# A change to a kernel

A Trainium2 kernel in raw Bass. Each change is traced through the code before it is run; then its result is given, and at the end why.

## The inputs

The reference program's inputs, by name, type and shape:

~~~text
x: float32 [4, 64, 64, 1024]
L0_conv_w_in: float32 [8, 64]
L0_conv_w_qk: float32 [1024, 512]
L0_conv_w_out: float32 [64, 8]
L0_conv_rel_bias: float32 [32, 8]
L1_conv_W: float32 [1024, 1024]
L1_conv_b: float32 [1024]
L1_conv_threshold: float32 []
~~~

## The kernel

This version passes the check below. Parts that the changes do not touch are left out, as marked.

~~~python
from contextlib import ExitStack
import numpy as np
import concourse.bass as bass
from concourse import mybir
F32 = mybir.dt.float32
F16 = mybir.dt.float16
ALU = mybir.AluOpType
ACT = mybir.ActivationFunctionType
AX = mybir.AxisListType
P = 128
NB, NC, NF, T = 4, 64, 64, 1024
NH = 8
TB = T // P
TOK = NC * NF
NT = TOK // P
GROUP = 32
BUCKETS = 32
CH = 512
NCH = TOK // CH
CB = NH * NF // P
EPS = 1e-5
SCALE = float(NF) ** -0.5
WQK_UP, W_UP = 64.0, 256.0
BAND = 3 * P
MROW, BROW, KROWS = 64, 96, 112
PVW = 2 * NF + 1
INW = P + 2 * NH
MUSES = 2 * TB + 1
POOL_J = (3, 6)
DVE_J = tuple(j for j in range(T // P) if j not in POOL_J)
ENGINES = 5
# ... lines 32 to 43 left out
    base = np.zeros((P, T), np.float16)
# ... lines 45 to 73 left out
def build(nc, x, w_in, w_qk, w_out, rel_bias, W, bvec, thr, C, out):
    ctx = ExitStack()
    with ctx:
        def sb(name, shape, dt):
            return ctx.enter_context(nc.sbuf_tensor(name, shape, dt))
        def sem(name):
            return ctx.enter_context(nc.semaphore(name))
        wqk_d = nc.dram_tensor("wqk_split", (NH, P, 2 * CB * P), F16, kind="Internal").ap()
        w_d = nc.dram_tensor("w_split", (P, 2 * TB * T), F16, kind="Internal").ap()
        dvec_d = nc.dram_tensor("bias_vectors", (NH, 2, 2, 512), F16, kind="Internal").ap()
        xT = sb("xT", [P, TB, TOK], F32)
        xrT = sb("xrT", [P, TB, NH * NF], F32)
        rev = sb("rev", [P, P], F16)
        gavg = sb("gavg", [P, P], F32)
        idin = sb("idin", [P, INW], F32)
        ident = idin[:, 0:P]
# ... lines 90 to 109 left out
        AREA = 17408
        area = sb("area", [P, AREA], F32)
        used = [0]
        def start_layout():
            used[0] = 0
        def view(words, dt=F32):
            a = area[:, used[0]:used[0] + words]
            used[0] += words
            assert used[0] <= AREA, used[0]
            return a.bitcast(F16) if dt == F16 else a
        start_layout()
        xld = [view(4 * T).rearrange("p (u t) -> p u t", u=4) for _ in range(2)]
        start_layout()
        view(4 * T)
        ld_w = [view(T) for _ in range(2)]
        wT_hi = view(TB * T // 2, F16).rearrange("p (k e) -> p k e", k=TB)
        wT_lo = view(TB * T // 2, F16).rearrange("p (k e) -> p k e", k=TB)
        bstage = view(2 * 2 * 512 // 2, F16).rearrange("p (s l k) -> p s l k", s=2, l=2)
        bucket_sb = view(1024)
        side_sb = view(2 * P)
        rb_sb = view(NH)
        ones = view(P)
        winrep = view(NH)
        woutrep = view(NC)
        parity = view(2)
        fmask = view(16)
        hilo = view(2)
        side_v = [view(NH) for _ in range(2)]
        side_h = [view(NH // 2, F16) for _ in range(2)]
        side_l = [view(NH) for _ in range(2)]
        side_x = [view(NH) for _ in range(2)]
        start_layout()
        xr_hi = view(CB * T // 2, F16).rearrange("p (k t) -> p k t", k=CB)
        xr_lo = view(CB * T // 2, F16).rearrange("p (k t) -> p k t", k=CB)
        QA = [view(T // 2, F16) for _ in range(2)]
        KA = [view(T // 2, F16) for _ in range(2)]
        QB = [view(T // 2, F16) for _ in range(2)]
        KB = [view(T // 2, F16) for _ in range(2)]
        wq = [view(2 * CB * P // 2, F16).rearrange("p (l k d) -> p l k d", l=2, k=CB) for _ in range(2)]
        V = [view(TB * (PVW + 1) // 2, F16).rearrange("p (k v) -> p k v", k=TB) for _ in range(2)]
        D = [view(2 * BAND // 2, F16).rearrange("p (l w) -> p l w", l=2) for _ in range(2)]
        DM = [view(BAND // 2, F16) for _ in range(2)]
        P32 = [view(T) for _ in range(2)]
        Phi = [view(T // 2, F16) for _ in range(2)]
        Plo = [view(T // 2, F16) for _ in range(2)]
        off = view(TB * NH).rearrange("p (k h) -> p k h", k=TB)
# ... lines 156 to 160 left out
        GH, GL = [], []
        for _ in range(2):
            for part in (GH, GL):
                part.append(view(TB * CH // 2, F16).rearrange("p (k n) -> p k n", k=TB))
        WH = view(TB * T // 2, F16).rearrange("p (k e) -> p k e", k=TB)
        WL = view(TB * T // 2, F16).rearrange("p (k e) -> p k e", k=TB)
# ... lines 167 to 170 left out
        Y = [view(CH) for _ in range(2)]
        ps = ctx.enter_context(nc.psum_tensor("ps", [P, 8, CH], F32))
        def bank(k):
            return ps[:, k, :]
        def inblock(u, k):
            return ps[:, 3 * (u % 2) + k // 3, (k % 3) * INW:(k % 3 + 1) * INW]
        def inparts(u, a, z):
            two = ps[:, 3 * (u % 2):3 * (u % 2) + 2, 0:3 * INW].rearrange("p b (q v) -> p b q v", q=3)[:, :, :, a:z]
            one = ps[:, 3 * (u % 2) + 2, 0:2 * INW].rearrange("p (q v) -> p q v", q=2)[:, :, a:z]
            return two, one
        def otile(i, a, b):
            return ps[:, 5 + i // 3, (i % 3) * PVW + a:(i % 3) * PVW + b]
        phase = sem("phase")
        carrier = sem("wait_carrier")
        st_done, sum_done = sem("statistics_done"), sem("sums_done")
        ld = sem("ld")
        ldw = [sem(f"ldw{s}") for s in range(2)]
        su_pe, su_act, su_dve, su_st = sem("su_pe"), sem("su_act"), sem("su_dve"), sem("su_st")
        chain = sem("chain")
        xl = [sem(f"x_loaded{s}") for s in range(2)]
        xt_done = sem("xT_written")
        tile_done = sem("tiles_projected")
        mom_rdy, gm_rdy, var_rdy, sq_rdy, gn_rdy = (sem(n) for n in ("moments", "group_means", "variance", "root", "norm_ready"))
        xn_rdy, xt_bank, xh_rdy, xlo_rdy = (sem(n) for n in ("xr_normalised", "xr_transposed", "xr_head", "xr_rest"))
        kc_ld = sem("krow_loaded")
        off_rdy = sem("offsets_ready")
        init_v = sem("ones_columns")
        wq_ld = [sem(f"wqk_loaded{s}") for s in range(2)]
        d_ld = [sem(f"band_loaded{s}") for s in range(2)]
# ... lines 200 to 208 left out
        g_rdy, gh_rdy, gl_rdy, mm_rdy, gate_rdy = (sem(n) for n in ("g_ready", "g_head", "g_rest", "product_ready", "gate_ready"))
# ... lines 210 to 212 left out
        def alone(eng):
            eng.sem_inc(carrier, 1)
        def end_phase_sp(sp, done):
            sp.sem_inc(phase, 1)
            sp.wait_ge(phase, ENGINES * done)
            alone(sp)
        def end_phase(eng, done):
            alone(eng)
            eng.drain().then_inc(phase, 1)
            eng.wait_ge(phase, ENGINES * done)
            alone(eng)
        PH = 4
        def num(b, h):
            return b * NH + h[0] * 2 + h[1]
        def half_num(b, h):
            return b * (NH // 2) + h[0] + h[1] // 2
        def par(h):
            return h[1] % 2
        PROJ = {0: 0, 2: 1}
        SLOTS = {6 + k: k for k in range(MUSES - 1)}
        SLOTS[23] = MUSES - 1
        def mbank(h, u):
            return bank(3 + (par(h) + u) % 2)
        TURNS = [0, 1, 2, 3, 4, 5, 6, 7, None, 8, 9, 10, 11, 12, 13, 14, 15, None]
        def turn_bank(i):
            return bank(TURNS.index(i) % 3)
        def wait_turn(eng, prev, cur, b, i):
            q = TURNS.index(i) - 3
            if TURNS[q] is None:
                q -= 3
            if q < 0 and prev is None:
                return
            eng.wait_ge(e_done, num(b, cur if q >= 0 else prev) * 2 * TB + TURNS[q] + 1)
        def wait_rest(eng, b, h, j):
            if j in POOL_J:
                eng.wait_ge(lo_pool, num(b, h) * len(POOL_J) + POOL_J.index(j) + 1)
            else:
                eng.wait_ge(lo_done, num(b, h) * len(DVE_J) + DVE_J.index(j) + 1)
        def x1_columns(k, g, half):
            return xT[:, k, half * (TOK // 2):(half + 1) * (TOK // 2)].rearrange(
                "p (q i n) -> p q i n", q=4, i=4)[:, :, bass.ds(g, 1), :].rearrange("p q i n -> p q (i n)")
        def band(j, half):
            a, z = max(P * (j - 1), CH * half), min(P * (j + 2), CH * (half + 1))
            return (a - CH * half, z - CH * half, a - P * (j - 1)) if a < z else None
        def hankel(src):
            return bass.AP(tensor=src.tensor, offset=src.offset, ap=[[1, P], *[list(d) for d in list(src.ap)[1:]]])
        block = ctx.enter_context(nc.Block())
        @block.sync
        def _(sp):
            for dst, src in ((ident[:, :], C["ident"]), (rev[:, :], C["rev"]), (gavg[:, :], C["gavg"]),
                             (ones, C["ones"]), (parity, C["parity"]), (fmask, C["fmask"]),
                             (basemask[:, :], C["basemask"]), (mxmask[:, :, :].rearrange("p a b -> p (a b)"), C["mxmask"]),
                             (bucket_sb[0:BUCKETS, :], C["bucket"]), (side_sb[0:BUCKETS, :], C["side"]),
                             (hilo, C["hilo"]), (rb_sb[0:BUCKETS, :], rel_bias)):
                sp.dma_start(dst, src).then_inc(ld, 16)
            with nc.allow_non_contiguous_dma(reason="a few thousand words of small weights"):
                w_in_t = w_in.rearrange("h c -> c h")
                w_out_t = w_out.rearrange("c h -> h c")
                for q in range(2):
                    sp.dma_start(winrep[q:P:2, :], w_in_t).then_inc(ld, 16)
                for h in range(NH):
                    sp.dma_start(woutrep[16 * h:16 * h + 16, :],
                                 w_out_t[h:h + 1, :].to_broadcast((16, NC))).then_inc(ld, 16)
                sp.dma_start(bcol[:, :], bvec.rearrange("(k p) -> p k", p=P)).then_inc(ld, 16)
                sp.dma_start(thrc[:, :], thr.rearrange("(a k) -> a k", a=1).to_broadcast((P, 1))).then_inc(ld, 16)
            def load_x(b, g2, s):
                sp.dma_start(xld[s], x.rearrange("b (p i) t -> b p i t", i=NT)[
                    bass.ds(b, 1), :, bass.ds(g2 * 8 + 4 * s, 4), :].rearrange("a p i t -> (a p) i t")).then_inc(xl[s], 16)
            load_x(0, 0, 0)
            for n in range(2 * TB):
                if n >= 2:
                    sp.wait_ge(su_pe, n - 1)
                if n < TB:
                    sp.dma_start(ld_w[n % 2][:, 0:NH * NF], w_qk[n * P:(n + 1) * P, :]).then_inc(ldw[n % 2], 16)
                else:
                    sp.dma_start(ld_w[n % 2], W[(n - TB) * P:(n - TB + 1) * P, :]).then_inc(ldw[n % 2], 16)
                if n == TB:
                    sp.wait_ge(su_dve, 2 * TB)
                    for h in range(NH):
                        for l, part in enumerate((wT_hi, wT_lo)):
                            sp.dma_start(wqk_d[h, :, l * CB * P:(l + 1) * CB * P].rearrange("p (k d) -> p k d", k=CB),
                                         part[:, 0:CB, h * P:(h + 1) * P]).then_inc(su_st, 16)
            sp.wait_ge(su_dve, 4 * TB + 1)
            for l, part in enumerate((wT_hi, wT_lo)):
                sp.dma_start(w_d[:, l * TB * T:(l + 1) * TB * T], part.rearrange("p k e -> p (k e)")).then_inc(su_st, 16)
            sp.dma_start(dvec_d.rearrange("h s l k -> h (s l k)"),
                         bstage[0:NH].rearrange("p s l k -> p (s l k)")).then_inc(su_st, 16)
            sp.wait_ge(su_st, 16 * (2 * NH + 3))
            for s in range(2):
                sp.sem_inc(stored[s], 16)
            end_phase_sp(sp, 1)
            def batch(b, more):
                load_x(b, 0, 1)
                with sp.Fori(0, NCH // 2 - 1) as g2:
                    for s in range(2):
                        sp.wait_ge(tile_done, b * NT + g2 * 8 + 4 * s + 12)
                        load_x(b, g2 + 1, s)
                end_phase_sp(sp, b * PH + 2)
                for s in range(2):
                    sp.dma_start(KA[s][MROW:KROWS, :], C["krow"]).then_inc(kc_ld, 16)
                def load_head(h, waits):
                    n, s = num(b, h), par(h)
                    hd = h[0] * 2 + h[1]
                    if waits:
                        sp.wait_ge(pj_rdy, n * 2 - 2)
                    sp.dma_start(wq[s], wqk_d[bass.ds(hd, 1), :, :]
                                 .rearrange("a p (l k d) -> (a p) l k d", l=2, k=CB)).then_inc(wq_ld[s], 16)
                    if waits:
                        sp.wait_ge(m_rdy, n * MUSES - MUSES)
                    for side in range(2):
                        src = dvec_d[bass.ds(hd, 1), side, 0:1, side * 192:side * 192 + 192]
                        sp.dma_start(DM[s][:, side * 192:side * 192 + 192].unsqueeze(1), hankel(src)).then_inc(dm_ld[s], 16)
                    if waits:
                        sp.wait_ge(s_rdy, n * 2 * TB - 2 * TB)
                    for side in range(2):
                        src = dvec_d[bass.ds(hd, 1), side, :, side * 192:side * 192 + 192]
                        sp.dma_start(D[s][:, :, side * 192:side * 192 + 192],
                                     hankel(src)).then_inc(d_ld[s], 16)
                for c in range(2):
                    load_head((0, c), False)
                with sp.Fori(0, NH // 2 - 1) as hp:
                    for c in range(2):
                        load_head((hp, 2 + c), True)
                end_phase_sp(sp, b * PH + 3)
                for l, part in enumerate((WH, WL)):
                    sp.dma_start(part.rearrange("p k e -> p (k e)"), w_d[:, l * TB * T:(l + 1) * TB * T]).then_inc(w_ld, 16)
                end_phase_sp(sp, b * PH + 4)
                ob = out.rearrange("b (p i) t -> b p i t", i=NT)
                def store(cc):
                    for e in range(TB):
                        sp.wait_ge(os_rdy, b * (NCH * TB) + cc * TB + e + 1)
                        sp.dma_start(ob[bass.ds(b, 1), :, bass.ds(cc * 4, 4), e * P:(e + 1) * P]
                                     .rearrange("a p i t -> (a p) i t"),
                                     ost[e % 2].rearrange("p (u e) -> p u e", u=4)).then_inc(stored[e % 2], 16)
                with sp.Fori(0, NCH - 1) as cc:
                    store(cc)
                if more:
                    sp.wait_ge(mm_rdy, b * (NCH * TB) + (NCH - 1) * TB)
                    load_x(b + 1, 0, 0)
                store(NCH - 1)
                for s in range(2):
                    sp.wait_ge(stored[s], b * (16 * NCH * TB // 2) + 16 * NCH * TB // 2 + 16)
                end_phase_sp(sp, b * PH + 5)
            with sp.Fori(0, NB - 1) as b:
                batch(b, True)
            batch(NB - 1, False)
        @block.tensor
        def _(pe):
            pe.wait_ge(ld, 16 * (12 + 2 + NH + 2))
            for n in range(2 * TB):
                pe.wait_ge(ldw[n % 2], 16 * (n // 2 + 1))
                if n >= 4:
                    pe.wait_ge(su_dve, 2 * (n - 4) + 2)
                for k in range(CB if n < TB else TB):
                    mm = pe.transpose(ps[:, 2 * (n % 4) + k // 4, (k % 4) * P:(k % 4 + 1) * P],
                                      ld_w[n % 2][:, k * P:(k + 1) * P], ident[:, :])
                mm.then_inc(su_pe, 1)
            pe.wait_ge(su_dve, 4 * TB)
            for s in range(2):
                pe.matmul(bank(s)[0:NH, :], rb_sb[0:BUCKETS, :], bucket_sb[0:BUCKETS, s * 512:(s + 1) * 512],
                          start=True, stop=True)
                pe.matmul(bank(2 + s)[:, 0:NH], side_sb[0:BUCKETS, s * P:(s + 1) * P], rb_sb[0:BUCKETS, :],
                          start=True, stop=True)
            pe.matmul(bank(4)[:, 0:NH], ones, winrep, start=True, stop=True).then_inc(su_pe, 1)
            end_phase(pe, 1)
            with pe.Fori(0, NB) as b:
                with pe.Fori(0, NCH // 2) as g2:
                    for s in range(2):
                        pe.wait_ge(xl[s], b * (16 * NCH // 2) + g2 * 16 + 16)
                        for u in range(4):
                            n = b * NT + g2 * 8 + 4 * s + u
                            pe.wait_ge(xt_done, n + 1)
                            for k in range(TB):
# ... lines 386 to 399 left out
                def project(h, half):
                    s = par(h)
                    out_bank = mbank(h, half)
                    pe.wait_ge(m_free, num(b, h) * MUSES + half + 1)
                    if half == 0:
                        pe.wait_ge(wq_ld[s], half_num(b, h) * 16 + 16)
                    for k in range(CB):
                        for l, (wl, xs) in enumerate(((0, xr_hi), (0, xr_lo), (1, xr_hi))):
                            mm = pe.matmul(out_bank, wq[s][:, wl, k, :], xs[:, k, half * CH:(half + 1) * CH],
                                           start=(k == 0 and l == 0), stop=(k == CB - 1 and l == 2))
                    mm.then_inc(pj_rdy, 1)
                def m_use(h, u):
                    n, s = num(b, h), par(h)
                    MB = mbank(h, u)
# ... lines 414 to 426 left out
                    else:
                        pe.wait_ge(mx_rdy, n + 1)
                        pe.transpose(MB[0:TB, 0:P], mx[:, :], ident[:, :]).then_inc(m_rdy, 1)
                def scores(prev, cur, nxt, j):
                    n, s = num(b, cur), par(cur)
# ... lines 432 to 434 left out
                    for half in range(2):
# ... lines 436 to 446 left out
                        mm.then_inc(s_rdy, 1)
                def pv(h, j, part, first=False):
                    n, s = num(b, h), par(h)
                    if part == 0:
# ... lines 451 to 478 left out
                for half in range(2):
                    pe.wait_ge(xlo_rdy, b * 2 * CB + CB * half + CB)
                    project((0, 0), half)
                for u in range(MUSES):
# ... lines 483 to 511 left out
                end_phase(pe, b * PH + 4)
                def y_transpose(cc, e, first):
                    n = b * (NCH * TB) + cc * TB + e
                    pe.wait_ge(y_rdy, n + 1)
                    if not first:
                        pe.wait_ge(os_rdy, n - 1)
                    for u in range(4):
                        mm = pe.transpose(bank(4 + e % 2)[:, u * P:(u + 1) * P], Y[e % 2][:, u * P:(u + 1) * P], ident[:, :])
                    mm.then_inc(yt_rdy, 1)
                def chunk(cc, s, first):
                    base = b * (NCH * TB) + cc * TB
                    for e in range(TB):
                        if e == 0:
                            pe.wait_ge(gl_rdy, base + TB)
                        if not (first and e < 4):
                            pe.wait_ge(gate_rdy, base + e - 3)
                        for k in range(TB):
                            for l, (wp, gp) in enumerate(((WH, GH), (WH, GL), (WL, GH))):
                                mm = pe.matmul(bank(e % 4), wp[:, k, e * P:(e + 1) * P], gp[s][:, k, :],
                                               start=(k == 0 and l == 0), stop=(k == TB - 1 and l == 2))
                        mm.then_inc(mm_rdy, 1)
                        if e >= 2:
                            y_transpose(cc, e - 2, first and e < 4)
                        elif not first:
                            y_transpose(cc - 1, e + 6, False)
                pe.wait_ge(w_ld, b * 32 + 32)
                chunk(0, 0, True)
                with pe.Fori(0, NCH // 2 - 1) as c2:
                    for c in range(2):
                        chunk(c2 * 2 + (c + 1), (c + 1) % 2, False)
                chunk(NCH - 1, 1, False)
                for e in (TB - 2, TB - 1):
                    y_transpose(NCH - 1, e, False)
                end_phase(pe, b * PH + 5)
        @block.scalar
        def _(act):
            for n in range(2 * TB):
                act.wait_ge(su_pe, n + 1)
                if n == TB:
                    act.wait_ge(su_st, 16 * 2 * NH)
                kk = CB if n < TB else TB
                src = ps[:, 2 * (n % 4):2 * (n % 4) + 2, :].rearrange("p a (k e) -> p (a k) e", k=4)[:, 0:kk, :]
                e0 = (n % TB) * P
                nc.scalar.activation(wT_hi[:, 0:kk, e0:e0 + P], src, ACT.Copy,
                                     scale=WQK_UP if n < TB else W_UP).then_inc(su_act, 1)
            act.sem_inc(sum_done, 4)
            act.sem_inc(xt_done, 2)
            end_phase(act, 1)
            with act.Fori(0, NB) as b:
                with act.Fori(0, NCH // 2) as g2:
                    for u in range(8):
                        act.wait_ge(tile_done, b * NT + g2 * 8 + u + 9)
                        two, one = inparts(u, 0, P)
                        nc.scalar.activation(xT[:, 0:6, bass.ds((g2 * 8 + u) * P, P)].rearrange("p (b q) n -> p b q n", b=2),
                                             two, ACT.Copy)
                        nc.scalar.activation(xT[:, 6:8, bass.ds((g2 * 8 + u) * P, P)], one, ACT.Copy)
                        dst = xrT[:, :, :].rearrange("p k (a i) -> p k a i", i=NT)
                        dst = dst[:, :, :, bass.ds(g2 * 8 + u, 1)].rearrange("p k a i -> p k (a i)")
                        two, one = inparts(u, P, INW)
                        nc.scalar.activation(dst[:, 0:6, :].rearrange("p (b q) a -> p b q a", b=2), two, ACT.Copy)
                        nc.scalar.activation(dst[:, 6:8, :], one, ACT.Copy).then_inc(xt_done, 1)
                end_phase(act, b * PH + 2)
                act.wait_ge(var_rdy, b * 2 + 1)
                nc.scalar.activation(tiny[:, 1, :], tiny[:, 0, :], ACT.Sqrt).then_inc(sq_rdy, 1)
                for n in range(2 * CB):
                    act.wait_ge(xt_bank, b * 2 * CB + n + 1)
                    nc.scalar.activation(xr_hi[:, n % CB, (n // CB) * CH:(n // CB + 1) * CH], bank(n), ACT.Copy).then_inc(xh_rdy, 1)
                def qk_heads(h, half):
                    n, s = num(b, h), par(h)
                    src = mbank(h, half)
                    cols = slice(half * CH, (half + 1) * CH)
                    act.wait_ge(pj_rdy, n * 2 + half + 1)
                    nc.scalar.activation(QB[s][0:64, cols], src[0:64, :], ACT.Copy, scale=1.0 / WQK_UP)
                    nc.scalar.activation(KB[s][64:P, cols], src[64:P, :], ACT.Copy, scale=1.0 / WQK_UP).then_inc(qk_hi, 1)
                def o_rest(h):
                    act.wait_ge(pv_done, num(b, h) * TB + TB)
                    nc.scalar.activation(olo[:, 0:6, :].rearrange("p (a q) d -> p a q d", a=2),
                                         ps[:, 5:7, 0:3 * PVW].rearrange("p a (q v) -> p a q v", q=3)[:, :, :, 0:NF], ACT.Copy)
                    nc.scalar.activation(olo[:, 6:8, :],
                                         ps[:, 7, 0:2 * PVW].rearrange("p (q v) -> p q v", q=2)[:, :, 0:NF],
                                         ACT.Copy).then_inc(olo_rdy, 1)
                def head(prev, cur, nxt):
                    n = num(b, cur)
                    for j in range(TB):
# ... lines 596 to 599 left out
                        if not (prev is None and j < 2):
                            wait_rest(act, b, cur if j >= 2 else prev, (j - 2) % TB)
                        for half in range(2):
                            act.wait_ge(s_rdy, n * 2 * TB + 2 * j + half + 1)
# ... lines 604 to 608 left out
                        if not (prev is None and j < 2):
                            act.wait_ge(pv_done, n * TB + j - 1)
                        nc.scalar.activation(Phi[j % 2], P32[j % 2], ACT.Copy).then_inc(hi_done, 1)
                qk_heads((0, 0), 0)
                qk_heads((0, 0), 1)
# ... lines 614 to 620 left out
                for g in range(4):
                    act.wait_ge(ot_rdy, b * 8 + 2 * g + 1)
                    nc.scalar.activation(osb[:, g, 0:CH], bank(2 * g), ACT.Copy).then_inc(ob_act, 1)
                act.wait_ge(op_rdy, b * (NCH * TB) + 1)
                with act.Fori(0, 4) as g:
# ... lines 626 to 637 left out
                def normalise(cc, k, free):
                    m = b * (NCH * TB) + cc * TB + k
                    if not free:
                        act.wait_ge(gl_rdy, m - 1)
                    nc.scalar.activation(g32[k % 2], xT[:, k, bass.ds(cc * CH, CH)], ACT.Identity,
                                         bias=nmr[:, k:k + 1], scale=rstd[:, k:k + 1]).then_inc(g_rdy, 1)
                def chunk(cc, first, more):
                    for e in range(TB):
                        n = b * (NCH * TB) + cc * TB + e
                        if more:
                            normalise(cc + 1, e, False)
                        act.wait_ge(mm_rdy, n + 1)
                        if not (first and e < 2):
                            act.wait_ge(th_rdy, n - 1)
                        nc.scalar.activation(gate[e % 2], bank(e % 4), ACT.Sigmoid, bias=bcol[:, e:e + 1],
                                             scale=1.0 / W_UP).then_inc(gate_rdy, 1)
                        act.wait_ge(gd_rdy, n + 1)
                        nc.scalar.activation(gate[e % 2], ubuf[e % 2], ACT.Abs).then_inc(ab_rdy, 1)
# ... lines 656 to 664 left out
        def _(pool):
            pool.sem_inc(o_done, 1)
            end_phase(pool, 1)
            with pool.Fori(0, NB) as b:
                end_phase(pool, b * PH + 2)
                def v_parts(h, first):
                    n, s = num(b, h), par(h)
                    src = xrT[:, :, bass.ds((h[0] * 2 + h[1]) * NF, NF)]
                    if not first:
                        pool.wait_ge(pv_done, n * TB - TB)
                    nc.gpsimd.tensor_copy(V[s][:, :, NF:2 * NF], src).then_inc(v_hi, 1)
                    pool.wait_ge(v_hi, n + 1)
                    alone(pool)
                    nc.gpsimd.tensor_tensor(V[s][:, :, 0:NF], src, V[s][:, :, NF:2 * NF], ALU.subtract).then_inc(v_rdy, 1)
                def scale_o(h):
                    n = num(b, h)
                    o = xrT[:, :, bass.ds((h[0] * 2 + h[1]) * NF, NF)]
                    pool.wait_ge(o_free, n + 1)
                    alone(pool)
                    nc.gpsimd.tensor_tensor(o, o, osum[:, :].unsqueeze(2).to_broadcast((P, TB, NF)), ALU.mult).then_inc(o_done, 1)
                def p_rest_pool(h, j):
                    n = num(b, h)
                    pool.wait_ge(hi_done, n * TB + j + 1)
                    pool.wait_ge(pv_done, n * TB + j - 1)
                    nc.gpsimd.tensor_tensor(Plo[j % 2], P32[j % 2], Phi[j % 2], ALU.subtract).then_inc(lo_pool, 1)
                def head(prev, cur, nxt, second):
                    if prev:
                        scale_o(prev)
                    p_rest_pool(cur, POOL_J[0])
                    if nxt:
                        v_parts(nxt, second)
                    p_rest_pool(cur, POOL_J[1])
# ... lines 697 to 710 left out
                def rest(cc, s, k):
                    m = b * (NCH * TB) + cc * TB + k
                    pool.wait_ge(gh_rdy, m + 1)
                    nc.gpsimd.tensor_tensor(GL[s][:, k, :], g32[k % 2], GH[s][:, k, :], ALU.subtract).then_inc(gl_rdy, 1)
                def chunk(cc, s, first, more):
                    for e in range(TB):
                        n = b * (NCH * TB) + cc * TB + e
                        if more:
                            rest(cc + 1, 1 - s, e)
                        pool.wait_ge(th_rdy, n + 1)
                        if not (first and e < 2):
                            pool.wait_ge(yt_rdy, n - 1)
                        nc.gpsimd.tensor_tensor(Y[e % 2], ubuf[e % 2], xT[:, e, bass.ds(cc * CH, CH)], ALU.add).then_inc(y_rdy, 1)
                for k in range(TB):
                    rest(0, 0, k)
                chunk(0, 0, True, True)
                with pool.Fori(0, NCH // 2 - 1) as c2:
                    for c in range(2):
                        chunk(c2 * 2 + (c + 1), (c + 1) % 2, False, True)
                chunk(NCH - 1, 1, False, False)
                end_phase(pool, b * PH + 5)
        @block.vector
        def _(dve):
            dve.wait_ge(ld, 16 * (12 + 2 + NH + 2))
            nc.vector.tensor_tensor(kin, winrep.unsqueeze(2).to_broadcast((P, NH, 2)),
                                    parity.unsqueeze(1).to_broadcast((P, NH, 2)), ALU.mult)
            for il in range(TB):
                nc.vector.tensor_tensor(kout[:, il, :, :], woutrep.unsqueeze(2).to_broadcast((P, NC, 2)),
                                        fmask[:, 2 * il:2 * il + 2].unsqueeze(1).to_broadcast((P, NC, 2)), ALU.mult)
            for n in range(2 * TB):
                dve.wait_ge(su_act, n + 1)
                kk = CB if n < TB else TB
                src = ps[:, 2 * (n % 4):2 * (n % 4) + 2, :].rearrange("p a (k e) -> p (a k) e", k=4)[:, 0:kk, :]
                e0 = (n % TB) * P
                nc.vector.scalar_tensor_tensor(out=wT_lo[:, 0:kk, e0:e0 + P], in0=src, scalar=WQK_UP if n < TB else W_UP,
                                               in1=wT_hi[:, 0:kk, e0:e0 + P], op0=ALU.mult, op1=ALU.subtract).then_inc(su_dve, 2)
            dve.wait_ge(su_pe, 2 * TB + 1)
            link = [0]
            def step(ins):
                link[0] += 1
                ins.then_inc(chain, 1)
                dve.wait_ge(chain, link[0])
            nc.vector.tensor_scalar(sumw[:, :], bank(4)[:, 0:NH], 0.5, None, ALU.mult)
            for s in range(2):
                nc.vector.tensor_copy(bstage[0:NH, s, 0, :], bank(s)[0:NH, :])
                nc.vector.tensor_copy(side_v[s], bank(2 + s)[:, 0:NH])
                step(nc.vector.tensor_copy(side_h[s], bank(2 + s)[:, 0:NH]))
                nc.vector.tensor_tensor(bstage[0:NH, s, 1, :], bank(s)[0:NH, :], bstage[0:NH, s, 0, :], ALU.subtract)
                step(nc.vector.tensor_tensor(side_l[s], side_v[s], side_h[s], ALU.subtract))
                step(nc.vector.tensor_scalar(side_x[s], side_l[s], hilo[:, 1:2], None, ALU.mult))
                step(nc.vector.scalar_tensor_tensor(out=side_l[s], in0=side_h[s], scalar=hilo[:, 0:1], in1=side_x[s],
                                                    op0=ALU.mult, op1=ALU.add))
            nc.vector.tensor_tensor(basea[:, :], side_l[0], side_l[1], ALU.subtract)
            nc.vector.tensor_copy(basec[:, :], side_l[1]).then_inc(su_dve, 1)
            dve.sem_inc(tile_done, 8)
            dve.sem_inc(m_free, 2)
            end_phase(dve, 1)
            SETUP_STEPS = link[0]
            NORM_STEPS = 10
            with dve.Fori(0, NB) as b:
# ... lines 771 to 773 left out
                    def step(ins):
                        count[0] += 1
                        ins.then_inc(chain, 1)
                        dve.wait_ge(chain, b * (2 * NORM_STEPS + 1) + first + count[0])
# ... lines 778 to 806 left out
                with dve.Fori(0, NCH // 2) as g2:
                    for s in range(2):
                        dve.wait_ge(xt_done, b * NT + g2 * 8 + 4 * s + 4 + 2)
                        for k in range(TB):
                            nc.vector.bn_stats(st[:, k, bass.ds(g2 * 2 + s, 1), :].rearrange("p a q -> p (a q)"),
                                               xT[:, k, bass.ds((g2 * 2 + s) * CH, CH)]).then_inc(st_done, 1)
                end_phase(dve, b * PH + 2)
                norm(0)
                nc.vector.tensor_tensor(off[:, :, :], nmr[:, :].unsqueeze(2).to_broadcast((P, TB, NH)),
                                        sumw[:, :].unsqueeze(1).to_broadcast((P, TB, NH)), ALU.mult).then_inc(off_rdy, 1)
                dve.wait_ge(off_rdy, b + 1)
                alone(dve)
                for k in range(TB):
                    row = xrT[:, k, :].rearrange("p (h f) -> p h f", h=NH)
                    nc.vector.scalar_tensor_tensor(out=row, in0=row, scalar=rstd[:, k:k + 1],
                                                   in1=off[:, k, :].unsqueeze(2).to_broadcast((P, NH, NF)),
                                                   op0=ALU.mult, op1=ALU.add).then_inc(xn_rdy, 1)
                for n in range(2 * CB):
                    dve.wait_ge(xh_rdy, b * 2 * CB + n + 1)
                    cols = slice((n // CB) * CH, (n // CB + 1) * CH)
                    nc.vector.tensor_tensor(xr_lo[:, n % CB, cols], bank(n), xr_hi[:, n % CB, cols], ALU.subtract).then_inc(xlo_rdy, 1)
                def qk_rests(h, half):
                    n, s = num(b, h), par(h)
# ... lines 830 to 842 left out
                def m_read(h, u):
                    n, s = num(b, h), par(h)
                    MB = mbank(h, u)
# ... lines 846 to 851 left out
                    else:
                        nc.vector.tensor_tensor(QA[s][MROW:MROW + TB, :].rearrange("p (a q) -> p a q", a=TB),
                                                MB[0:TB, 0:P].unsqueeze(1).to_broadcast((TB, TB, P)), mxmask[:, :, :],
                                                ALU.mult).then_inc(row_rdy, 1)
                        dve.wait_ge(row_rdy, n + 1)
                        dve.sem_inc(m_free, 1)
                def p_rest(h, j, free):
                    n = num(b, h)
                    dve.wait_ge(hi_done, n * TB + j + 1)
                    if not free:
                        dve.wait_ge(pv_done, n * TB + j - 1)
                    nc.vector.tensor_tensor(Plo[j % 2], P32[j % 2], Phi[j % 2], ALU.subtract).then_inc(lo_done, 1)
                def o_out(h):
                    n = num(b, h)
                    o = xrT[:, :, bass.ds((h[0] * 2 + h[1]) * NF, NF)]
                    two = ps[:, 5:7, 0:3 * PVW].rearrange("p a (q v) -> p a q v", q=3)
                    one = ps[:, 7, 0:2 * PVW].rearrange("p (q v) -> p q v", q=2)
                    dve.wait_ge(olo_rdy, n + 1)
                    dve.wait_ge(o_done, n + 1)
                    nc.vector.reciprocal(osum[:, 0:6].rearrange("p (a q) -> p a q", a=2), two[:, :, :, 2 * NF])
                    nc.vector.reciprocal(osum[:, 6:8], one[:, :, 2 * NF])
                    nc.vector.tensor_tensor(o[:, 0:6, :].rearrange("p (a q) d -> p a q d", a=2), two[:, :, :, NF:2 * NF],
                                            olo[:, 0:6, :].rearrange("p (a q) d -> p a q d", a=2), ALU.add)
                    nc.vector.tensor_tensor(o[:, 6:8, :], one[:, :, NF:2 * NF], olo[:, 6:8, :], ALU.add).then_inc(o_free, 1)
                def head(prev, cur, nxt):
                    for j in range(TB):
# ... lines 878 to 903 left out
                with dve.Fori(0, 4) as g:
                    for half in range(2):
                        for k in range(TB):
# ... lines 907 to 913 left out
                            dve.wait_ge(x1_done, n + 1)
                            nc.vector.bn_stats(st[:, k, bass.ds(g * 2 + half, 1), :].rearrange("p a q -> p (a q)"), cols).then_inc(st_done, 1)
                norm(1)
                end_phase(dve, b * PH + 4)
                def head_part(cc, s, k):
                    m = b * (NCH * TB) + cc * TB + k
                    dve.wait_ge(g_rdy, m + 1)
                    nc.vector.tensor_copy(GH[s][:, k, :], g32[k % 2]).then_inc(gh_rdy, 1)
                def stage(cc, e, n):
                    dve.wait_ge(yt_rdy, n + 1)
                    dve.wait_ge(stored[e % 2], b * (16 * NCH * TB // 2) + cc * (16 * TB // 2) + 16 * (e // 2) + 16)
                    nc.vector.tensor_copy(ost[e % 2], bank(4 + e % 2)).then_inc(os_rdy, 1)
                def chunk(cc, s, first, more):
                    base = b * (NCH * TB) + cc * TB
                    for e in range(TB):
                        n = base + e
                        if more:
                            if e == 0 and not first:
                                dve.wait_ge(mm_rdy, base)
                            head_part(cc + 1, 1 - s, e)
                        if not (first and e < 2):
                            dve.wait_ge(y_rdy, n - 1)
                        nc.vector.tensor_scalar(ubuf[e % 2], xT[:, e, bass.ds(cc * CH, CH)], rstd[:, e:e + 1], nmr[:, e:e + 1],
                                                ALU.mult, ALU.add).then_inc(u_rdy, 1)
                        dve.wait_ge(u_rdy, n + 1)
                        dve.wait_ge(gate_rdy, n + 1)
                        nc.vector.tensor_tensor(ubuf[e % 2], ubuf[e % 2], gate[e % 2], ALU.mult).then_inc(gd_rdy, 1)
                        dve.wait_ge(ab_rdy, n + 1)
                        nc.vector.scalar_tensor_tensor(out=ubuf[e % 2], in0=gate[e % 2], scalar=thrc[:, 0:1], in1=ubuf[e % 2],
                                                       op0=ALU.is_ge, op1=ALU.mult).then_inc(th_rdy, 1)
                        if e >= 2:
                            stage(cc, e - 2, n - 2)
                        elif not first:
                            stage(cc - 1, e + 6, n - 2)
# ... lines 948 to 957 left out
def kernel(**inputs):
# ... lines 959 to 962 left out
    def give(name, a):
        a = np.ascontiguousarray(a)
        arrays[name] = a
        return nc.dram_tensor(name, a.shape, mybir.dt.from_np(a.dtype), kind="ExternalInput").ap()
# ... lines 967 to 972 left out
    out = nc.dram_tensor("out", (NB, TOK, T), F32, kind="ExternalOutput").ap()
# ... lines 974 to 977 left out
~~~

## The check

Each version is built for the chip and then run in the instruction-level simulator with its race detector on. The run must end, and the outputs must be finite and agree with the reference within bounds. A version can fail by a data race, a semaphore race, a deadlock, NaN or inf, wrong values, a read of memory that it has not written, or a refusal by the build. The simulator fills memory that was never written with NaN and refuses most reads of bytes that still belong to an earlier tile. The race detector takes semaphore waits and drains, with what follows from them, as order. Queue order serves between TensorE's matmuls and transposes, except in the row-tile case below; on another engine it does not order a compute instruction's write after an earlier compute instruction's read, whatever the distance. It also counts as data races, when nothing orders them, two engines on one PSUM bank and 32-partition quadrant, reads included; two matmuls from different row tiles of one tiling mode into one bank and quadrant; and two Pool instructions in which different Q7 cores both read or both write the same 16 partitions, the cores being counted from each operand's start partition. A wait on an engine's compute instruction covers its earlier compute instructions. Most reads of SBUF or PSUM bytes last written under another tensor's name are refused, padding included.

## Change 1, to the kernel above

~~~diff
--- before.py
+++ after.py
@@ -119,25 +119,31 @@
             return a.bitcast(F16) if dt == F16 else a
         start_layout()
         xld = [view(4 * T).rearrange("p (u t) -> p u t", u=4) for _ in range(2)]
-        start_layout()
-        view(4 * T)
-        ld_w = [view(T) for _ in range(2)]
         wT_hi = view(TB * T // 2, F16).rearrange("p (k e) -> p k e", k=TB)
         wT_lo = view(TB * T // 2, F16).rearrange("p (k e) -> p k e", k=TB)
-        bstage = view(2 * 2 * 512 // 2, F16).rearrange("p (s l k) -> p s l k", s=2, l=2)
-        bucket_sb = view(1024)
-        side_sb = view(2 * P)
-        rb_sb = view(NH)
-        ones = view(P)
-        winrep = view(NH)
-        woutrep = view(NC)
-        parity = view(2)
-        fmask = view(16)
-        hilo = view(2)
-        side_v = [view(NH) for _ in range(2)]
-        side_h = [view(NH // 2, F16) for _ in range(2)]
-        side_l = [view(NH) for _ in range(2)]
-        side_x = [view(NH) for _ in range(2)]
+        ld_w = [xT[:, n // 4, (n % 4) * T:(n % 4 + 1) * T] for n in range(2 * TB)]
+        wqT_hi, wqT_lo = (xT[:, 4, q * CB * T // 2:(q + 1) * CB * T // 2].bitcast(F16).rearrange("p (k e) -> p k e", k=CB)
+                          for q in range(2))
+        used[0] = 0
+        def small(words, dt=F32):
+            a = xT[:, 5, used[0]:used[0] + words]
+            used[0] += words
+            assert used[0] <= TOK, used[0]
+            return a.bitcast(F16) if dt == F16 else a
+        bstage = small(2 * 2 * 512 // 2, F16).rearrange("p (s l k) -> p s l k", s=2, l=2)
+        bucket_sb = small(1024)
+        side_sb = small(2 * P)
+        rb_sb = small(NH)
+        ones = small(P)
+        winrep = small(NH)
+        woutrep = small(NC)
+        parity = small(2)
+        fmask = small(16)
+        hilo = small(2)
+        side_v = [small(NH) for _ in range(2)]
+        side_h = [small(NH // 2, F16) for _ in range(2)]
+        side_l = [small(NH) for _ in range(2)]
+        side_x = [small(NH) for _ in range(2)]
         start_layout()
         xr_hi = view(CB * T // 2, F16).rearrange("p (k t) -> p k t", k=CB)
         xr_lo = view(CB * T // 2, F16).rearrange("p (k t) -> p k t", k=CB)
@@ -184,7 +190,9 @@
         carrier = sem("wait_carrier")
         st_done, sum_done = sem("statistics_done"), sem("sums_done")
         ld = sem("ld")
-        ldw = [sem(f"ldw{s}") for s in range(2)]
+        id_ld = sem("identity_loaded")
+        w_st = sem("w_stored")
+        ldw = [sem(f"ldw{s}") for s in range(6)]
         su_pe, su_act, su_dve, su_st = sem("su_pe"), sem("su_act"), sem("su_dve"), sem("su_st")
         chain = sem("chain")
         xl = [sem(f"x_loaded{s}") for s in range(2)]
@@ -259,7 +267,17 @@
         block = ctx.enter_context(nc.Block())
         @block.sync
         def _(sp):
-            for dst, src in ((ident[:, :], C["ident"]), (rev[:, :], C["rev"]), (gavg[:, :], C["gavg"]),
+            def load_x(b, g2, s):
+                sp.dma_start(xld[s], x.rearrange("b (p i) t -> b p i t", i=NT)[
+                    bass.ds(b, 1), :, bass.ds(g2 * 8 + 4 * s, 4), :].rearrange("a p i t -> (a p) i t")).then_inc(xl[s], 16)
+            sp.dma_start(ident[:, :], C["ident"]).then_inc(id_ld, 16)
+            for q in range(2):
+                sp.dma_start(xT[:, q, :].rearrange("p (n c) -> p n c", n=4)[:, :, 0:NH * NF],
+                             w_qk[4 * q * P:4 * (q + 1) * P, :].rearrange("(n p) c -> p n c", n=4)).then_inc(ldw[q], 16)
+            for q in range(4):
+                sp.dma_start(xT[:, 2 + q // 2, (q % 2) * 2 * T:(q % 2 + 1) * 2 * T].rearrange("p (n c) -> p n c", n=2),
+                             W[2 * q * P:2 * (q + 1) * P, :].rearrange("(n p) c -> p n c", n=2)).then_inc(ldw[2 + q], 16)
+            for dst, src in ((rev[:, :], C["rev"]), (gavg[:, :], C["gavg"]),
                              (ones, C["ones"]), (parity, C["parity"]), (fmask, C["fmask"]),
                              (basemask[:, :], C["basemask"]), (mxmask[:, :, :].rearrange("p a b -> p (a b)"), C["mxmask"]),
                              (bucket_sb[0:BUCKETS, :], C["bucket"]), (side_sb[0:BUCKETS, :], C["side"]),
@@ -275,29 +293,18 @@
                                  w_out_t[h:h + 1, :].to_broadcast((16, NC))).then_inc(ld, 16)
                 sp.dma_start(bcol[:, :], bvec.rearrange("(k p) -> p k", p=P)).then_inc(ld, 16)
                 sp.dma_start(thrc[:, :], thr.rearrange("(a k) -> a k", a=1).to_broadcast((P, 1))).then_inc(ld, 16)
-            def load_x(b, g2, s):
-                sp.dma_start(xld[s], x.rearrange("b (p i) t -> b p i t", i=NT)[
-                    bass.ds(b, 1), :, bass.ds(g2 * 8 + 4 * s, 4), :].rearrange("a p i t -> (a p) i t")).then_inc(xl[s], 16)
             load_x(0, 0, 0)
-            for n in range(2 * TB):
-                if n >= 2:
-                    sp.wait_ge(su_pe, n - 1)
-                if n < TB:
-                    sp.dma_start(ld_w[n % 2][:, 0:NH * NF], w_qk[n * P:(n + 1) * P, :]).then_inc(ldw[n % 2], 16)
-                else:
-                    sp.dma_start(ld_w[n % 2], W[(n - TB) * P:(n - TB + 1) * P, :]).then_inc(ldw[n % 2], 16)
-                if n == TB:
-                    sp.wait_ge(su_dve, 2 * TB)
-                    for h in range(NH):
-                        for l, part in enumerate((wT_hi, wT_lo)):
-                            sp.dma_start(wqk_d[h, :, l * CB * P:(l + 1) * CB * P].rearrange("p (k d) -> p k d", k=CB),
-                                         part[:, 0:CB, h * P:(h + 1) * P]).then_inc(su_st, 16)
+            sp.wait_ge(su_dve, 2 * TB)
+            for h in range(NH):
+                for l, part in enumerate((wqT_hi, wqT_lo)):
+                    sp.dma_start(wqk_d[h, :, l * CB * P:(l + 1) * CB * P].rearrange("p (k d) -> p k d", k=CB),
+                                 part[:, :, h * P:(h + 1) * P]).then_inc(su_st, 16)
             sp.wait_ge(su_dve, 4 * TB + 1)
-            for l, part in enumerate((wT_hi, wT_lo)):
-                sp.dma_start(w_d[:, l * TB * T:(l + 1) * TB * T], part.rearrange("p k e -> p (k e)")).then_inc(su_st, 16)
             sp.dma_start(dvec_d.rearrange("h s l k -> h (s l k)"),
                          bstage[0:NH].rearrange("p s l k -> p (s l k)")).then_inc(su_st, 16)
-            sp.wait_ge(su_st, 16 * (2 * NH + 3))
+            for l, part in enumerate((wT_hi, wT_lo)):
+                sp.dma_start(w_d[:, l * TB * T:(l + 1) * TB * T], part.rearrange("p k e -> p (k e)")).then_inc(w_st, 16)
+            sp.wait_ge(su_st, 16 * (2 * NH + 1))
             for s in range(2):
                 sp.sem_inc(stored[s], 16)
             end_phase_sp(sp, 1)
@@ -307,6 +314,7 @@
                     for s in range(2):
                         sp.wait_ge(tile_done, b * NT + g2 * 8 + 4 * s + 12)
                         load_x(b, g2 + 1, s)
+                sp.wait_ge(w_st, 32)
                 end_phase_sp(sp, b * PH + 2)
                 for s in range(2):
                     sp.dma_start(KA[s][MROW:KROWS, :], C["krow"]).then_inc(kc_ld, 16)
@@ -358,16 +366,18 @@
             batch(NB - 1, False)
         @block.tensor
         def _(pe):
-            pe.wait_ge(ld, 16 * (12 + 2 + NH + 2))
+            pe.wait_ge(id_ld, 16)
             for n in range(2 * TB):
-                pe.wait_ge(ldw[n % 2], 16 * (n // 2 + 1))
+                if n % 4 == 0 or n >= TB and n % 2 == 0:
+                    pe.wait_ge(ldw[n // 4 if n < TB else 2 + (n - TB) // 2], 16)
                 if n >= 4:
                     pe.wait_ge(su_dve, 2 * (n - 4) + 2)
                 for k in range(CB if n < TB else TB):
                     mm = pe.transpose(ps[:, 2 * (n % 4) + k // 4, (k % 4) * P:(k % 4 + 1) * P],
-                                      ld_w[n % 2][:, k * P:(k + 1) * P], ident[:, :])
+                                      ld_w[n][:, k * P:(k + 1) * P], ident[:, :])
                 mm.then_inc(su_pe, 1)
             pe.wait_ge(su_dve, 4 * TB)
+            pe.wait_ge(ld, 16 * (11 + 2 + NH + 2))
             for s in range(2):
                 pe.matmul(bank(s)[0:NH, :], rb_sb[0:BUCKETS, :], bucket_sb[0:BUCKETS, s * 512:(s + 1) * 512],
                           start=True, stop=True)
@@ -521,11 +531,11 @@
                 def chunk(cc, s, first):
                     base = b * (NCH * TB) + cc * TB
                     for e in range(TB):
-                        if e == 0:
-                            pe.wait_ge(gl_rdy, base + TB)
                         if not (first and e < 4):
                             pe.wait_ge(gate_rdy, base + e - 3)
                         for k in range(TB):
+                            if e == 0:
+                                pe.wait_ge(gl_rdy, base + k + 1)
                             for l, (wp, gp) in enumerate(((WH, GH), (WH, GL), (WL, GH))):
                                 mm = pe.matmul(bank(e % 4), wp[:, k, e * P:(e + 1) * P], gp[s][:, k, :],
                                                start=(k == 0 and l == 0), stop=(k == TB - 1 and l == 2))
@@ -547,12 +557,10 @@
         def _(act):
             for n in range(2 * TB):
                 act.wait_ge(su_pe, n + 1)
-                if n == TB:
-                    act.wait_ge(su_st, 16 * 2 * NH)
                 kk = CB if n < TB else TB
                 src = ps[:, 2 * (n % 4):2 * (n % 4) + 2, :].rearrange("p a (k e) -> p (a k) e", k=4)[:, 0:kk, :]
                 e0 = (n % TB) * P
-                nc.scalar.activation(wT_hi[:, 0:kk, e0:e0 + P], src, ACT.Copy,
+                nc.scalar.activation((wqT_hi if n < TB else wT_hi)[:, :, e0:e0 + P], src, ACT.Copy,
                                      scale=WQK_UP if n < TB else W_UP).then_inc(su_act, 1)
             act.sem_inc(sum_done, 4)
             act.sem_inc(xt_done, 2)
@@ -731,19 +739,19 @@
                 end_phase(pool, b * PH + 5)
         @block.vector
         def _(dve):
-            dve.wait_ge(ld, 16 * (12 + 2 + NH + 2))
+            for n in range(2 * TB):
+                dve.wait_ge(su_act, n + 1)
+                kk = CB if n < TB else TB
+                src = ps[:, 2 * (n % 4):2 * (n % 4) + 2, :].rearrange("p a (k e) -> p (a k) e", k=4)[:, 0:kk, :]
+                e0 = (n % TB) * P
+                nc.vector.scalar_tensor_tensor(out=(wqT_lo if n < TB else wT_lo)[:, :, e0:e0 + P], in0=src, scalar=WQK_UP if n < TB else W_UP,
+                                               in1=(wqT_hi if n < TB else wT_hi)[:, :, e0:e0 + P], op0=ALU.mult, op1=ALU.subtract).then_inc(su_dve, 2)
+            dve.wait_ge(ld, 16 * (11 + 2 + NH + 2))
             nc.vector.tensor_tensor(kin, winrep.unsqueeze(2).to_broadcast((P, NH, 2)),
                                     parity.unsqueeze(1).to_broadcast((P, NH, 2)), ALU.mult)
             for il in range(TB):
                 nc.vector.tensor_tensor(kout[:, il, :, :], woutrep.unsqueeze(2).to_broadcast((P, NC, 2)),
                                         fmask[:, 2 * il:2 * il + 2].unsqueeze(1).to_broadcast((P, NC, 2)), ALU.mult)
-            for n in range(2 * TB):
-                dve.wait_ge(su_act, n + 1)
-                kk = CB if n < TB else TB
-                src = ps[:, 2 * (n % 4):2 * (n % 4) + 2, :].rearrange("p a (k e) -> p (a k) e", k=4)[:, 0:kk, :]
-                e0 = (n % TB) * P
-                nc.vector.scalar_tensor_tensor(out=wT_lo[:, 0:kk, e0:e0 + P], in0=src, scalar=WQK_UP if n < TB else W_UP,
-                                               in1=wT_hi[:, 0:kk, e0:e0 + P], op0=ALU.mult, op1=ALU.subtract).then_inc(su_dve, 2)
             dve.wait_ge(su_pe, 2 * TB + 1)
             link = [0]
             def step(ins):
~~~

### Trace

1. The diff, hunk by hunk.
- Layout: `wT_hi`, `wT_lo` follow both `xld` slots in `area`. `ld_w` becomes 16 views of `xT` blocks 0 to 3, `wqT_hi` and `wqT_lo` lie in block 4, and the small tables in block 5.
- Semaphores: `id_ld`, `w_st`, six `ldw`.
- SP: `load_x` moves up; `ident` loads on its own; six batched weight DMAs replace the 16-trip loop; the `ld` list loses one entry; the `w_d` stores count on `w_st`.
- SP batch: `sp.wait_ge(w_st, 32)` before the phase end.
- PE setup: waits on `id_ld`, the grouped `ldw`, and later `ld`.
- PE chunk: `gl_rdy` is awaited per `k`.
- ACT and DVE setup: targets split by `n < TB`, the `su_st` wait removed, `kin`/`kout` moved after the split loop.

2. Space and columns. `area`: xld 2 x 4096 = 8192 words, plus 4096 + 4096 = 16384, and the limit is 17408. `xT` rows per block hold TOK = 4096 words. `ld_w[15]` is block 3, columns 3072 to 4096. `wqT` takes CB*T//2 = 2048 words each, so 4096. The small tables add 1024 + 1024 + 256 + 8 + 128 + 8 + 64 + 2 + 16 + 2 + 16 + 8 + 16 + 16 = 2588 words, and `assert used[0] <= TOK` holds.

3. `ldw` grouping. `n % 4 == 0 or n >= TB and n % 2 == 0` fires at n = 0, 4 (ldw 0, 1) and at 8, 10, 12, 14 (ldw 2 to 5). The W transfer q = 1 goes to block 2, columns 2048 to 4096, which are `ld_w[10]` and `ld_w[11]`. With q = 3 it is block 3, the same half: tiles 14 and 15. Each semaphore gets 16 once and is awaited at 16. The grouping is consistent.

4. Do the new DMA operands agree in shape? For q = 0 the destination is `xT[:, q, :].rearrange("p (n c) -> p n c", n=4)[:, :, 0:NH * NF]`, that is [128, 4, 512]. The source is `w_qk[4 * q * P:4 * (q + 1) * P, :].rearrange("(n p) c -> n p c", n=4)`, whose result is in the order n, p, c: [4, 128, 512]. The two shapes differ in their first two dims. For W the destination is [128, 2, 1024] and the source `rearrange("(n p) c -> n p c", n=2)` is [2, 128, 1024]. The counts match (262144 each), the dims do not.

5. Could such a copy still mean the right thing? Paired in order of elements, the destination's (p=0, n=1) is its second row of 512, while the source's second row is (n=0, p=1), weight row 1. The transposes of `ld_w[1]` need weight row 128 in partition 0. So partition 0 would hold rows 0, 1, 2, 3 instead of 0, 128, 256, 384. `ld_w[n]` would have permuted rows, and `wqT` and `wT`, its transposes, permuted columns. So no reading of this copy gives correct weights.

6. Which comes first, a refusal or wrong numbers? Every other visible copy makes the dims equal, even where nothing but shape calls for it: `DM[s][...].unsqueeze(1)` against a three-dim `hankel(src)`, and `mxmask[:, :, :].rearrange("p a b -> p (a b)")`. That is how code reads under a builder that compares the shapes of the two sides. The Trainium skill, in its DMA page, lets the two access patterns have different slowest dims when it chooses the engine count, so the hardware itself does not demand equality. It does not say what the builder compares. A builder that compares only counts would leave wrong values.

7. `ld` count. The list has lost `ident`, so 11 entries remain; with 2 `winrep`, 8 `woutrep`, `bcol` and `thrc` the total is 23, as in `16 * (11 + 2 + NH + 2)`. PE takes this before the `rb_sb` matmuls and DVE before `kin`. `ident` itself is closed by `pe.wait_ge(id_ld, 16)`.

8. The removed `su_st` wait on ACT. Formerly n = 8 overwrote `wT_hi`, still being stored. Now n < 8 writes `wqT_hi` in `xT` block 4 and n >= 8 writes `wT_hi` in `area`; no bytes are shared. PE's reuse of PSUM stays guarded by `su_dve, 2 * (n - 4) + 2`: at n = 4 that is 2, after DVE's trip 0. The slice `[:, :, e0:e0 + P]` has 4 rows for `wqT` and 8 for `wT`, equal to `kk`.

9. Do setup reads of `xT` end before the first batch writes it? SP waits `su_st` at 16 * 17; the increments are 16 wqk stores plus one dvec store, 17. PE and DVE drain in `end_phase(…, 1)`. ACT's first batch write of `xT` comes after that phase. Closed.

10. The late `w_d` stores. They read `area` words 8192 to 16384 during phase 2, where `xld` writes only words 0 to 8192. `sp.wait_ge(w_st, 32)` precedes `end_phase_sp(sp, b * PH + 2)`, so the attention layout and the later `w_d` load come after. In later batches 32 is already reached.

11. Deadlock in setup? DVE no longer waits for `ld` before its splits; its trip n needs `su_act` n + 1, ACT's needs `su_pe` n + 1, PE's needs, beyond its loads, only DVE's trip n - 4. After 16 trips `su_dve` is 32 = 4 * TB, PE issues the bias matmuls, and DVE's wait for `2 * TB + 1` is met. No cycle.

12. The `gl_rdy` wait per k. At chunk 0, e = 0, k = 0 PE needs `gl_rdy` base + 1, raised by Pool after `rest(0, 0, 0)`, itself after `gh_rdy`. So GH and GL of column k are both ready. At k = 7 the wait is base + 8, the old value. Slot reuse is still held by DVE's `mm_rdy, base`. Closed.

13. Weighing. The synchronisation and space of the change close. Steps 4 and 5 do not: six transfers pair [128, n, c] with [n, 128, c]. Certain on every schedule, this is met at the first `sp.dma_start` of weights while the kernel is being built. A refusal by the builder is the likeliest first failure; failing that, permuted weight rows would give wrong values. `scores`, `m_use` and `norm`, partly left out, do not bear on it.

Verdict before the run: the build refuses it (chance of passing: 4 in 100).

### Result

The version passed the check.

## Why change 1 passed

A near version failed with a semaphore race:

~~~text
SemaphoreRace: PE (I-709) waits for semaphore $107 ldw0 >= 16, which can be met by SP (I-53) (incremented it to 16) and also by SP (I-57) (incremented it to 32): on hardware the wait may pass after either.
~~~

From that version to this one:

~~~diff
--- before.py
+++ after.py
@@ -193,5 +193,5 @@
         id_ld = sem("identity_loaded")
         w_st = sem("w_stored")
-        ldw = [sem(f"ldw{s}") for s in range(4)]
+        ldw = [sem(f"ldw{s}") for s in range(6)]
         su_pe, su_act, su_dve, su_st = sem("su_pe"), sem("su_act"), sem("su_dve"), sem("su_st")
         chain = sem("chain")
@@ -272,8 +272,10 @@
                     bass.ds(b, 1), :, bass.ds(g2 * 8 + 4 * s, 4), :].rearrange("a p i t -> (a p) i t")).then_inc(xl[s], 16)
             sp.dma_start(ident[:, :], C["ident"]).then_inc(id_ld, 16)
-            for n in range(TB):
-                sp.dma_start(ld_w[n][:, 0:NH * NF], w_qk[n * P:(n + 1) * P, :]).then_inc(ldw[n % 4], 16)
-            for n in range(TB):
-                sp.dma_start(ld_w[TB + n], W[n * P:(n + 1) * P, :]).then_inc(ldw[n % 4], 16)
+            for q in range(2):
+                sp.dma_start(xT[:, q, :].rearrange("p (n c) -> p n c", n=4)[:, :, 0:NH * NF],
+                             w_qk[4 * q * P:4 * (q + 1) * P, :].rearrange("(n p) c -> p n c", n=4)).then_inc(ldw[q], 16)
+            for q in range(4):
+                sp.dma_start(xT[:, 2 + q // 2, (q % 2) * 2 * T:(q % 2 + 1) * 2 * T].rearrange("p (n c) -> p n c", n=2),
+                             W[2 * q * P:2 * (q + 1) * P, :].rearrange("(n p) c -> p n c", n=2)).then_inc(ldw[2 + q], 16)
             for dst, src in ((rev[:, :], C["rev"]), (gavg[:, :], C["gavg"]),
                              (ones, C["ones"]), (parity, C["parity"]), (fmask, C["fmask"]),
@@ -367,5 +369,6 @@
             pe.wait_ge(id_ld, 16)
             for n in range(2 * TB):
-                pe.wait_ge(ldw[n % 4], 16 * (n // 4 + 1))
+                if n % 4 == 0 or n >= TB and n % 2 == 0:
+                    pe.wait_ge(ldw[n // 4 if n < TB else 2 + (n - TB) // 2], 16)
                 if n >= 4:
                     pe.wait_ge(su_dve, 2 * (n - 4) + 2)
~~~

The near version broke in the weight loads. The rule comes from the message: a wait must not be one that an increment it does not count can meet, unless that increment is ordered after the wait or after the increments it counts. The near version sent eight `w_qk` loads and eight `W` loads into `ldw[n % 4]` with nothing between them, so `ldw0` served n = 0 and n = 4 of each set. The message names PE's wait `ldw0 >= 16`, met by SP I-53 (to 16) or I-57 (to 32). I-53 and I-57 are likely the n = 0 and n = 4 loads of `w_qk`.

Here six semaphores serve six DMAs: `ldw[q]` for two and `ldw[2 + q]` for four. Each rises once, to 16, and PE waits on each once at 16, at n = 0, 4, 8, 10, 12 and 14. The DMA page gives the chip's reason: with two DMAs in flight on one semaphore, increments of the later can fill the count for the earlier. The kernel before the change also shared `ldw[n % 2]`, but `sp.wait_ge(su_pe, n - 1)` held each load until PE had consumed the one two trips earlier.

The pass also shows that the copies from `"(n p) c -> n p c"` were accepted and gave values within bounds. How the builder pairs their dims is not printed. Their behaviour on a chip is not run.

The trace in hindsight. Step 4 read the shapes and counts rightly; steps 5, 6 and 13 went wrong in what they drew from them. They assumed that a copy from `"(n p) c -> n p c"` to a `p n c` destination must be either refused or paired in plain element order. Step 5 concluded that "no reading of this copy gives correct weights", and step 13 called the fault "Certain on every schedule". Neither rule stands in the code. Step 6 itself says "It does not say what the builder compares". The habit of equal dims in other copies proves nothing about a refusal. The mismatch was worth noting as an open doubt, but it could not carry a chance of 4. The pass rules out a refusal, and it rules out row-permuted weights of a size that the check would see.

Step 3 had the real risk and closed it correctly: "Each semaphore gets 16 once and is awaited at 16". It did not say why that matters, namely that these loads are issued without a wait between them. The recounts in steps 2, 7, 9 and 10 hold: 2588 words, 23 loads, 17 stores, and `w_st` at 32. The near version's race is absent from the passing one.

To carry over. When paced loads become loads issued all at once, check that each completion semaphore serves one DMA in flight, or that every wait counts all the DMAs in flight on it. Where two sides of a copy differ in dim order and the builder's pairing is not known, keep it as a doubt and not as a certain fault.
